# A change to a kernel

A Trainium2 kernel in raw Bass for eight cores. Each change is traced through the code before it is run; then its result is given, and at the end why.

## The inputs

From the reference program:

~~~python
kernel_name = 'mk_seq_preln_d1_jaxref_1024_0ae864'
def setup_inputs(seed: int = 0):
    np.random.seed(seed)
    _w = jnp.asarray
    def _L0_attn_setup():
        import jax, jax.numpy as jnp
        import numpy as np
        D_MODEL = 1024
        SCALE = float(np.sqrt(D_MODEL))
        key = jax.random.key(seed)
        k1, k2, k3 = jax.random.split(key, 3)
        input_data = jax.random.normal(k1, (4, 2048, D_MODEL), dtype=jnp.float32)
        qk = jax.random.normal(k2, (D_MODEL, D_MODEL), dtype=jnp.float32) / SCALE
        ov = jax.random.normal(k3, (D_MODEL, D_MODEL), dtype=jnp.float32) / SCALE
        return {'input_data': input_data, 'qk': qk, 'ov': ov}
    _L0_attn_in = _L0_attn_setup()
    def _L0_ffn_setup():
        import jax, jax.numpy as jnp
        import numpy as np
        from jax import lax
        DIM = 1024
        N_EXPERTS = 16
        TOPK = 4
        N_GROUPS = 4
        TOPK_GROUPS = 2
        ROUTE_SCALE = 1.0
        INTER = 512
        SHARED_INTER = 2 * INTER
        def _gate(x, gate_w):
            T = x.shape[0]
            logits = x @ gate_w.T
            scores = jax.nn.softmax(logits.astype(jnp.float32), axis=-1)
            original_scores = scores
            g = scores.reshape(T, N_GROUPS, N_EXPERTS // N_GROUPS)
            group_scores = g.max(axis=-1)
            _, gidx = lax.top_k(group_scores, TOPK_GROUPS)
            gmask = jnp.zeros_like(group_scores).at[jnp.arange(T)[:, None], gidx].set(1.0)
            masked = (g * gmask[..., None]).reshape(T, N_EXPERTS)
            _, indices = lax.top_k(masked, TOPK)
            weights = jnp.take_along_axis(original_scores, indices, axis=1)
            weights = weights * ROUTE_SCALE
            return (weights.astype(x.dtype), indices)
        key = jax.random.key(seed)
        ks = jax.random.split(key, 8)
        s = lambda fan_in: 1.0 / np.sqrt(fan_in)
        return {'x': jax.random.normal(ks[0], (2, 1024, DIM), dtype=jnp.float32), 'gate_w': jax.random.normal(ks[1], (N_EXPERTS, DIM), dtype=jnp.float32) * s(DIM), 'w1': jax.random.normal(ks[2], (N_EXPERTS, DIM, INTER), dtype=jnp.float32) * s(DIM), 'w2': jax.random.normal(ks[3], (N_EXPERTS, INTER, DIM), dtype=jnp.float32) * s(INTER), 'w3': jax.random.normal(ks[4], (N_EXPERTS, DIM, INTER), dtype=jnp.float32) * s(DIM), 'ws1': jax.random.normal(ks[5], (DIM, SHARED_INTER), dtype=jnp.float32) * s(DIM), 'ws2': jax.random.normal(ks[6], (SHARED_INTER, DIM), dtype=jnp.float32) * s(SHARED_INTER), 'ws3': jax.random.normal(ks[7], (DIM, SHARED_INTER), dtype=jnp.float32) * s(DIM)}
    _L0_ffn_in = _L0_ffn_setup()
    _d = {
        "L0_attn_input_data": _L0_attn_in["input_data"],
        "L0_attn_qk": _L0_attn_in["qk"],
        "L0_attn_ov": _L0_attn_in["ov"],
        "L0_ffn_gate_w": _L0_ffn_in["gate_w"],
        "L0_ffn_w1": _L0_ffn_in["w1"],
        "L0_ffn_w2": _L0_ffn_in["w2"],
        "L0_ffn_w3": _L0_ffn_in["w3"],
        "L0_ffn_ws1": _L0_ffn_in["ws1"],
        "L0_ffn_ws2": _L0_ffn_in["ws2"],
        "L0_ffn_ws3": _L0_ffn_in["ws3"],
    }
    _x0 = _d["L0_attn_input_data"]
    _d["L0_attn_input_data"] = jax.random.normal(jax.random.fold_in(jax.random.key(seed), 1), (2, 8192, 1024), dtype=_x0.dtype)
    del _x0
    return _d
~~~

## The kernel

This version passes the check below. Parts that the changes do not touch are left out, as marked.

~~~python
import contextlib
import numpy as np
import concourse.bass as bass
import concourse.mybir as mybir
from concourse.bass_utils import run_bass_kernel_spmd
F32 = mybir.dt.float32
BF16 = mybir.dt.bfloat16
I32 = mybir.dt.int32
U32 = mybir.dt.uint32
AF = mybir.ActivationFunctionType
ALU = mybir.AluOpType
AX = mybir.AxisListType
D = 1024
SEQ = 8192
NSLOT = 16
NT = NSLOT * 128
NPANEL = 8
PKT = 8
NEXP = 16
NEX2 = NEXP + 2
# ... lines 21 to 27 left out
NTILE = (TOPK * NT + NEXP * 127) // 128
NROW = NTILE * 128
NW = NEXP * 128
WCOL = 12288
CVW = 2048
# ... lines 33 to 37 left out
TAB = {}
# ... lines 39 to 43 left out
JOBS = []
for _p in range(NPANEL):
    for _m in range(2 * _p, NSLOT):
        JOBS.append((_p, _m))
# ... lines 48 to 66 stand in the diff
                order.append(("ftp", m))
            elif d == 5:
                order.append(("fov", m))
    for p in range(NPANEL):
        j0, n = FIRST[p], FIRST[p + 1] - FIRST[p]
        steps = max(n - 2, 3)
# ... lines 73 to 84 stand in the diff
                    nu += 1
            after(j)
    j = len(JOBS)
    order += [("ll", j - 1), ("pt", j - 1), ("pv", j - 2)]
    after(j)
    order.append(("pv", j - 1))
    for d in range(1, 6):
        after(j + d)
    return order
ORDER = attention_order()
SUSERS = [(what, k) for what, k in ORDER if what in ("qk", "fov")]
SUIX = {use: i for i, use in enumerate(SUSERS)}
class Once:
# ... lines 98 to 100 left out
    def wait_ge(self, sem, value):
        if value > self.got.get(sem.name, 0):
            self.eng.wait_ge(sem, value)
            self.got[sem.name] = value
def _bcast(ap, inner):
    return bass.AP(ap.tensor, ap.offset, [list(ap.ap[0]), list(ap.ap[1]), [0, inner]])
def b3(a, inner):
    return a.rearrange("p (a b) -> p a b", b=inner)
def build_program():
    nc = bass.Bass("TRN2", target_bir_lowering=False)
    x_seq = nc.dram_tensor("x_seq", [SEQ, D], F32, kind="ExternalInput").ap()
    x_own = nc.dram_tensor("x_own", [NSLOT, 128, D], F32, kind="ExternalInput").ap()
    maskd = nc.dram_tensor("mask", [128, 512], F32, kind="ExternalInput").ap()
    identd = nc.dram_tensor("ident", [128, 128], F32, kind="ExternalInput").ap()
    qk_img = nc.dram_tensor("qk_img", [128, 8 * D], F32, kind="ExternalInput").ap()
    ov_img = nc.dram_tensor("ov_img", [128, 8 * D], F32, kind="ExternalInput").ap()
    gwt_img = nc.dram_tensor("gwt_img", [128, 128], F32, kind="ExternalInput").ap()
# ... lines 118 to 125 stand in the diff
        def sem(name):
            return stk.enter_context(nc.semaphore(name))
        def sb(name, shape, dt, on=stk):
            return on.enter_context(nc.sbuf_tensor(name, shape, dt))
        def ps(name, shape, dt, on):
            return on.enter_context(nc.psum_tensor(name, shape, dt))
# ... lines 132 to 135 left out
        ACC = sb("ACC", [128, NSLOT * D], F32)
        IDB = sb("IDB", [128, 128], BF16)
        attn = contextlib.ExitStack()
        STG = sb("STG", [128, 3 * D], F32, attn)
        XOWNF = sb("XOWNF", [128, D], F32, attn)
        XLNBF = sb("XLNBF", [128, 2 * D], BF16, attn)
        MASKBB = sb("MASKBB", [128, 512], BF16, attn)
        def acc(m):
            return ACC[:, m * D:(m + 1) * D]
        def smc(c, n=1):
# ... lines 146 to 153 stand in the diff
        C_RSTD, C_NMR = 64, 80
        def lncell(lane, k):
            return smc(32 + 8 * lane + k)
        Q = sb("Q", [128, 8 * NT], BF16, attn)
        OVB = sb("OVB", [128, 8 * D], BF16, attn)
        KP = [sb(f"KP{i}", [128, 8 * 1024], BF16, attn) for i in range(2)]
# ... lines 160 to 174 stand in the diff
        q_mm, q_evv, q_eva = sem("q_mm"), sem("q_evv"), sem("q_eva")
        qk_done, mx_done, nm_step, nm_done = sem("qk_done"), sem("mx_done"), sem("nm_step"), sem("nm_done")
        al_done, ex_done, ll_done = sem("al_done"), sem("ex_done"), sem("ll_done")
        pt_done, pt_ev, pv_done, ac_done = sem("pt_done"), sem("pt_ev"), sem("pv_done"), sem("ac_done")
        f_in, f_rl, f_norm, f_mm, f_add = sem("f_in"), sem("f_rl"), sem("f_norm"), sem("f_mm"), sem("f_add")
        f_bn, f_tp, f_tev = sem("f_bn"), sem("f_tp"), sem("f_tev")
        def qsl(dch, lo, n):
            return Q[:, dch * NT + lo: dch * NT + lo + n]
        def kslice(buf, dch, lo, n):
# ... lines 184 to 201 stand in the diff
        def nresc(j):
# ... lines 203 to 220 stand in the diff
                if what == "qk":
                    w.wait_ge(ex_done, n + 1)
                else:
# ... lines 224 to 258 stand in the diff
                elif what == "fnorm":
# ... lines 260 to 266 stand in the diff
            g.dma_start(dst, src).then_inc(cv_done, 16)
        def att_vector(v):
            w = Once(v)
            w.wait_ge(consts_set, 4)
            def unit(u):
                lane = u % 2
                w.wait_ge(x_ld[u % 3], 16 * (u // 3 + 1))
                w.wait_ge(u_norm, u - 1)
                w.wait_ge(u_stat, 4 * u)
                v.bn_stats(BST[:, 0:6], stg(u)[:, 0:512]).then_inc(u_stat, 1)
                v.bn_stats(BST[:, 6:12], stg(u)[:, 512:1024]).then_inc(u_stat, 1)
                w.wait_ge(u_stat, 4 * u + 2)
# ... lines 279 to 284 stand in the diff
                S = PS_S[SUIX[("qk", j)] % 2]
                w.wait_ge(qk_done, j + 1)
                w.wait_ge(nm_done, j - 1)
# ... lines 288 to 291 left out
                else:
# ... lines 293 to 298 left out
                    w.wait_ge(ex_done, FIRST[p])
                    v.tensor_add(smc(C_NM + m), smc(C_NM + m), smc(C_TMD + par)).then_inc(nm_done, 1)
            def ll(j):
                p, m = JOBS[j]
# ... lines 303 to 305 left out
                else:
                    w.wait_ge(al_done, nresc(j))
                    w.wait_ge(ll_done, FIRST[p])
                    v.scalar_tensor_tensor(smc(C_LL + m), smc(C_LL + m), smc(C_ALPHA + j % 3),
                                           smc(C_RSUM + j % 2), ALU.mult, ALU.add).then_inc(ll_done, 1)
            def pv(j):
# ... lines 312 to 318 stand in the diff
                    v.scalar_tensor_tensor(acc(m), acc(m), smc(C_ALPHA + j % 3), PS_PV[:, :],
                                           ALU.mult, ALU.add).then_inc(ac_done, 1)
            def fnorm(m):
# ... lines 322 to 324 left out
            def fov(m):
                S = PS_S[SUIX[("fov", m)] % 2]
# ... lines 327 to 331 left out
                w.wait_ge(u_stat, 4 * NUNIT if m >= 14 else 0)
                v.bn_stats(FST[:, 0:6], acc(m)[:, 0:512]).then_inc(f_bn, 1)
                v.bn_stats(FST[:, 6:12], acc(m)[:, 512:1024]).then_inc(f_bn, 1)
                w.wait_ge(f_bn, 3 * m + 2)
                v.bn_aggr(MV[:, 2 * m: 2 * m + 2], FST[:, :]).then_inc(f_bn, 1)
# ... lines 337 to 346 stand in the diff
                elif what == "ll":
                    ll(k)
                elif what == "pv":
                    pv(k)
                elif what == "fnorm":
                    fnorm(k)
                elif what == "fov":
                    fov(k)
        def att_scalar(s):
            w = Once(s)
            w.wait_ge(consts_set, 4)
            def unit(u):
                lane = u % 2
                w.wait_ge(u_stat, 4 * u + 4)
                s.activation(lncell(lane, LNV), lncell(lane, VAR), AF.Ln,
                             bias=CONST[:, 2:3]).then_inc(u_scale, 1)
                w.wait_ge(u_scale, 3 * u + 1)
                s.activation(lncell(lane, RSTD), lncell(lane, LNV), AF.Exp,
                             scale=CONST[:, 1:2]).then_inc(u_scale, 1)
                w.wait_ge(u_scale, 3 * u + 2)
# ... lines 367 to 380 stand in the diff
                p, m = JOBS[j]
                par, ext = j % 2, width(j)
                S = PS_S[SUIX[("qk", j)] % 2]
# ... lines 384 to 394 left out
            def pt(j):
                w.wait_ge(pt_done, j + 1)
                w.wait_ge(pv_done, j - 2)
                s.copy(PTS[:, (j % 3) * 1024: (j % 3) * 1024 + width(j)],
                       PSPT[:, 0:width(j)]).then_inc(pt_ev, 1)
            def fnorm(m):
# ... lines 401 to 403 left out
                s.activation(FB, acc(m), AF.Identity, scale=smc(C_RL + m % 2)).then_inc(f_norm, 1)
            def ftp(m):
                w.wait_ge(f_tp, m + 1)
                w.wait_ge(f_mm, m)
                s.copy(FT, PSTP[:, :]).then_inc(f_tev, 1)
            for what, k in ORDER:
                if what == "unit":
                    unit(k)
# ... lines 412 to 418 stand in the diff
                elif what == "pt":
                    pt(k)
                elif what == "fnorm":
                    fnorm(k)
                elif what == "ftp":
                    ftp(k)
# ... lines 425 to 441 stand in the diff
                p, m = JOBS[j]
                k = SUIX[("qk", j)]
# ... lines 444 to 453 stand in the diff
                             start=True, stop=False)
                for bank in range(width(j) // 512):
                    for dch in range(8):
                        ins = t.matmul(S[:, bank * 512:(bank + 1) * 512], qsl(dch, m * 128, 128),
                                       kslice(p % 2, dch, bank * 512, 512),
                                       start=(dch == 0 and bank != mask_bank), stop=(dch == 7))
                ins.then_inc(qk_done, 1)
# ... lines 461 to 466 stand in the diff
                ins.then_inc(pt_done, 1)
            def pv(j):
                p, m = JOBS[j]
# ... lines 470 to 475 stand in the diff
                        ins = t.matmul(PS_PV[:, half * 512:(half + 1) * 512], PTS[:, lo: lo + 128],
                                       vslice(p % 2, kt, half * 512, 512),
                                       start=(kt == 0), stop=(kt == nkt - 1))
                ins.then_inc(pv_done, 1)
# ... lines 480 to 485 stand in the diff
                ins.then_inc(f_tp, 1)
            def fov(m):
                k = SUIX[("fov", m)]
                w.wait_ge(ovb_in, 16)
                w.wait_ge(f_tev, m + 1)
                s_free(w, k)
                for half in range(2):
                    for dch in range(8):
                        ins = t.matmul(PS_S[k % 2][:, half * 512:(half + 1) * 512],
                                       FT[:, dch * 128:(dch + 1) * 128],
                                       OVB[:, dch * D + half * 512: dch * D + (half + 1) * 512],
# ... lines 497 to 503 stand in the diff
                elif what == "pt":
                    pt(k)
                elif what == "pv":
                    pv(k)
                elif what == "ftp":
                    ftp(k)
                elif what == "fov":
# ... lines 511 to 517 left out
        pan.close()
        attn.close()
        SIL = sb("SIL", [128, 1024], F32)
        WBS = [sb(f"WBS{h}", [128, WCOL], BF16) for h in range(2)]
        XF = sb("XF", [128, 8 * NT], BF16)
        WB1 = sb("WB1", [128, WCOL], BF16)
        XIN = sb("XIN", [128, 4 * D], BF16)
        APRS = sb("APRS", [128, 4096], BF16)
        SCR = sb("SCR", [128, 2 * D], F32)
# ... lines 527 to 542 left out
        WIXF, EI, TRIF = SCR[:, 0:2 * NTILE], SCR[:, 1280:1280 + NTILE], SCR[:, D + 128:D + 256]
        XRL = WB1[:, 0:3 * D]
        HOTB, HOTJ, TOKV = XRL[:, 0:1024], XRL[:, 1024:1024 + 8 * NTILE], XRL[:, 1664:1664 + 16 * NTILE]
        GWF, POSF = SCR[:, D:D + 128], SCR[:, D:D + TOPK * NSLOT]
# ... lines 547 to 553 left out
        XT, AB, AT = SCRB[:, 0:2048], SCRB[:, 2048:3072], SCRB[:, 3072:4096]
        H1 = [ps(f"H1_{i}", [128, 512], F32, stk) for i in range(2)]
        H3 = [ps(f"H3_{i}", [128, 512], F32, stk) for i in range(2)]
        YP = ps("YP", [128, 1024], F32, stk)
        XTP = ps("XTP", [128, 1024], BF16, stk)
        low = contextlib.ExitStack()
        LOP = ps("LOP", [128, 1024], BF16, low)
        low.close()
        low = contextlib.ExitStack()
        RANK = ps("RANK", [128, 512], F32, low)
        low.close()
        ATP = ps("ATP", [128, 512], BF16, stk)
        SORT = RANK[:, 288:288 + 2 * NTILE]
        APR = [(APRS, XF)[g % 2][:, 0:4096] for g in range(4)]
        WB = [XF[:, 4096:4096 + WCOL], WB1[:, :], WBS[0][:, :], WBS[1][:, :]]
        YSB = [APRS[:, 0:4096].bitcast(F32), XF[:, 0:4096].bitcast(F32)]
        NG = 12
        def tab(name):
            at, n = TAB[name]
            return TABS[:, at:at + n]
        def spread(ap, *dims):
            return bass.AP(ap.tensor, ap.offset, [list(ap.ap[0])] + [list(d) for d in dims])
        def xrow(m):
            return XRL[:, (m % 3) * D:(m % 3 + 1) * D]
        def xfs(dch, m):
            at = (m // 4) * 4096 + dch * 512 + (m % 4) * 128
            return XF[:, at: at + 128]
        def scr(lane):
            return SCR[:, lane * D:(lane + 1) * D]
        def xlo(lane):
            return XLO[:, lane * D:(lane + 1) * D]
        def sil(k):
            return SIL[:, (k % 2) * 512:(k % 2) * 512 + 512]
        def xin(i):
            return XIN[:, (i % 4) * D:(i % 4 + 1) * D]
        def two(buf, i, n):
            return buf[:, (i % 2) * n:(i % 2) * n + n]
        def ys(i):
            return YSB[(i // 2) % 2][:, (i % 2) * D:(i % 2) * D + D]
# ... lines 593 to 599 stand in the diff
        g_mm, g_log = sem("g_mm"), sem("g_log")
        r_step, r_log, r_exp, r_sel = sem("r_step"), sem("r_log"), sem("r_exp"), sem("r_sel")
        r_rank, r_pos, r_wix = sem("r_rank"), sem("r_pos"), sem("r_wix")
        xn_out = [sem(f"xn_out{i}") for i in range(3)]
        hot_b, hot_j, tokv, sort_mm, tok_set = sem("hot_b"), sem("hot_j"), sem("tokv"), sem("sort_mm"), sem("tok_set")
        s_h1, s_h3, s_silu, s_mul = sem("s_h1"), sem("s_h3"), sem("s_silu"), sem("s_mul")
        s_y, z_ev = sem("s_y"), sem("z_ev")
        x_in = [sem(f"x_in{i}") for i in range(4)]
        w13_in = [sem(f"w13_in{i}") for i in range(4)]
        w2_in = [sem(f"w2_in{i}") for i in range(4)]
        x_tp, x_ev, h1_mm, h3_mm = sem("x_tp"), sem("x_ev"), sem("h1_mm"), sem("h3_mm")
        h_silu, h_mul, a_tp, a_ev = sem("h_silu"), sem("h_mul"), sem("a_tp"), sem("a_ev")
        y_mm, y_ev0, y_ev1 = sem("y_mm"), sem("y_ev0"), sem("y_ev1")
        y_out = [sem(f"y_out{i}") for i in range(4)]
        g_in, c_add = [sem(f"g_in{i}") for i in range(NG)], sem("c_add")
        o_out = [sem(f"o_out{i}") for i in range(4)]
        NHB = 32
        EARLY = 12
        def ffn_sync(s):
# ... lines 619 to 629 stand in the diff
            for i in range(NTILE):
                j = tile_of(i)
                s.wait_ge(y_ev0, i + 1)
# ... lines 633 to 637 left out
            for q in range(4):
                s.wait_ge(o_out[q], 16 * NSLOT // 4)
        def ffn_gpsimd(g):
# ... lines 641 to 648 stand in the diff
                    w.wait_ge(tok_set, 1)
                    for q in range(3):
                        w.wait_ge(xn_out[q], 16 * ((NSLOT - q + 2) // 3))
# ... lines 652 to 657 left out
            def weights(i, name):
                w.wait_ge(r_wix, 1)
                w.wait_ge(cv_done, 16 * NCONV)
                if i == 0:
                    w.wait_ge(s_h3, NHB)
                elif i == 1:
                    w.wait_ge(sort_mm, NSLOT)
                elif i < 4:
                    w.wait_ge(s_h3, NHB) if name == "w13" else w.wait_ge(s_y, 2 * NSLOT)
                elif name == "w13":
# ... lines 668 to 674 left out
                if name == "w13":
                    g.indirect_dma_start(WB[i % 4][:, 0:8192], None, wb13[0:NW, :], ix,
                                         bounds_check=last, oob_is_err=False).then_inc(w13_in[i % 4], 16)
                else:
                    g.indirect_dma_start(WB[i % 4][:, 8192:WCOL], None, wb2[0:NW, :], ix,
# ... lines 680 to 705 left out
        def ffn_vector(v):
            w = Once(v)
            rstd, nmr = smc(C_RSTD, NSLOT), smc(C_NMR, NSLOT)
            w.wait_ge(gw_in, 16)
# ... lines 710 to 712 left out
            w.wait_ge(tab_in, 32)
# ... lines 714 to 716 left out
            def split(m):
                lane = m % 2
                w.wait_ge(t_norm, m + 1)
                w.wait_ge(t_hi, m - 2)
                w.wait_ge(xn_out[m % 3], 16 * (m // 3))
                v.tensor_copy(xrow(m), scr(lane)).then_inc(t_split, 1)
                w.wait_ge(t_split, 2 * m + 1)
                w.wait_ge(g_mm, m - 1)
                v.tensor_sub(xlo(lane), scr(lane), xrow(m)).then_inc(t_split, 1)
# ... lines 726 to 757 left out
            step(v.reduce_max(rmax, b3(LOG[:, :], 16), axis=AX.X, negate=True))
            v.tensor_tensor(b3(LOG[:, :], 16), b3(LOG[:, :], 16), _bcast(rmax, 16), ALU.add).then_inc(r_log, 1)
            w.wait_ge(r_exp, 1)
            step(v.reduce_sum(rsum, b3(EXPS[:, :], 16), axis=AX.X))
            step(v.reciprocal(rsum, rsum))
            step(v.tensor_tensor(b3(GSC[:, :], 16), b3(EXPS[:, :], 16), _bcast(rsum, 16), ALU.mult))
            step(v.reduce_max(GMAX[:, :], b3(GSC[:, :], 4), axis=AX.X))
# ... lines 765 to 773 left out
            step(v.reduce_sum(GSEL[:, :], b3(WA, 4), axis=AX.X))
            step(v.tensor_scalar(GSEL[:, :], GSEL[:, :], 2.0, None, ALU.is_lt))
            step(v.tensor_tensor(b3(MS[:, :], 4), b3(GSC[:, :], 4), _bcast(GSEL[:, :], 4), ALU.mult))
# ... lines 777 to 788 left out
            for k in range(TOPK):
                i = v.tensor_tensor(b3(ONEHOT[:, k * GT:(k + 1) * GT], 16),
# ... lines 791 to 798 left out
            step(v.tensor_tensor(b3(WA, 16), _bcast(TOT, 16), spread(tab("j16"), (0, 16), (1, 16)), ALU.is_gt))
            step(v.reduce_sum(TE, b3(WA, 16), axis=AX.X))
            step(v.tensor_tensor(b3(WA, 16), b3(tab("lt16"), 16), spread(TE, (0, 16), (1, 16)), ALU.mult))
            step(v.reduce_sum(START, b3(WA, 16), axis=AX.X))
            step(v.tensor_tensor(END, START, TE, ALU.add))
            step(v.scalar_tensor_tensor(b3(WC, 16), spread(START, (0, NSLOT), (1, 16)), 128.0,
                                        b3(RANK[:, 0:GT], 16), ALU.mult, ALU.add))
# ... lines 806 to 848 left out
            step(v.tensor_tensor(b3(PROD[:, 0:TOPK * GT], GT), b3(ONEHOT[:, :], GT),
                                 spread(GSC[:, 0:1], (0, TOPK), (1, GT)), ALU.mult))
            step(v.reduce_sum(CK[:, :], b3(PROD[:, 0:TOPK * GT], 16), axis=AX.X))
            wrow, wsame = WIXF[:, 0:NTILE], WIXF[:, NTILE:2 * NTILE]
            step(v.tensor_tensor(b3(PROD[:, 0:16 * NTILE], 16), spread(END, (0, NTILE), (1, 16)),
                                 spread(tab("i128"), (1, NTILE), (0, 16)), ALU.is_le))
            step(v.reduce_sum(EI, b3(PROD[:, 0:16 * NTILE], 16), axis=AX.X))
# ... lines 856 to 899 left out
        def ffn_scalar(s):
# ... lines 901 to 907 left out
            def norm(m):
                lane = m % 2
# ... lines 910 to 912 left out
                s.activation(scr(lane), acc(m), AF.Identity, scale=rstd[:, m:m + 1],
                             bias=nmr[:, m:m + 1]).then_inc(t_norm, 1)
            def evac(m):
                at = (m // 4) * 4096
                w.wait_ge(t_hi, m + 1)
                s.copy(b3(XF[:, at:at + 4096], 512)[:, :, (m % 4) * 128:(m % 4 + 1) * 128],
                       b3(XTP[:, :], 128)).then_inc(t_hiev, 1)
# ... lines 920 to 934 left out
            def token_values(m):
                w.wait_ge(hot_j, m + 1)
                w.wait_ge(sort_mm, m - 1)
                w.wait_ge(tab_in, 32)
                src, dst = two(HOTJ, m, 4 * NTILE), b3(two(TOKV, m, 8 * NTILE), 2 * NTILE)
                s.activation(dst[:, :, 0:NTILE], b3(src, NTILE), AF.Identity, scale=tab("p")).then_inc(tokv, 1)
                s.activation(dst[:, :, NTILE:2 * NTILE], b3(src, NTILE), AF.Identity, scale=float(m)).then_inc(tokv, 1)
# ... lines 942 to 959 left out
        def ffn_tensor(t):
            w = Once(t)
            w.wait_ge(gw_split, 2)
            def tp(m):
                lane = m % 2
                w.wait_ge(t_split, 2 * m + 1)
                w.wait_ge(t_hiev, m)
                for dch in range(8):
                    i = t.transpose(XTP[:, dch * 128:(dch + 1) * 128],
                                    xrow(m)[:, dch * 128:(dch + 1) * 128], IDB[:, :])
                i.then_inc(t_hi, 1)
                w.wait_ge(t_split, 2 * m + 2)
                w.wait_ge(t_loev, m)
                for dch in range(8):
                    i = t.transpose(LOP[:, dch * 128:(dch + 1) * 128],
                                    xlo(lane)[:, dch * 128:(dch + 1) * 128], IDB[:, :])
                i.then_inc(t_lo, 1)
            def logits(m):
                lane = m % 2
# ... lines 979 to 982 left out
                for lo, goff in ((False, 0), (True, 0), (False, 128)):
                    for dch in range(8):
                        lhs = xlo(lane)[:, dch * 128:(dch + 1) * 128] if lo else xfs(dch, m)
                        i = t.matmul(YP[:, (m % 2) * 512:(m % 2) * 512 + 16], lhs,
                                     GW[:, goff + dch * 16: goff + (dch + 1) * 16],
                                     start=(n == 0), stop=(n == 23))
                        n += 1
                i.then_inc(g_mm, 1)
# ... lines 991 to 997 stand in the diff
                for ps_h, mm, off in ((H1[k % 2], s_h1, 0), (H3[k % 2], s_h3, 4096)):
                    for dch in range(8):
                        lo = off + dch * 512 + ich * 128
                        at = g * 4096 + dch * 512
                        i = t.matmul(ps_h[:, :], WBS[half][:, lo: lo + 128], XF[:, at: at + 512],
                                     start=(dch == 0), stop=(dch == 7))
                    i.then_inc(mm, 1)
            def shared_down(tt):
# ... lines 1006 to 1011 stand in the diff
                        lo = 8192 + (b % 4) * 1024 + h * 512
                        at = b * 512 + q * 128
                        i = t.matmul(YP[:, h * 512:(h + 1) * 512], APR[g][:, at: at + 128],
                                     WBS[b // 4][:, lo: lo + 512], start=(b == 0), stop=(b == 7))
# ... lines 1016 to 1029 left out
            for m in range(NSLOT):
                tp(m)
# ... lines 1032 to 1072 left out
            def tp_x(i):
                w.wait_ge(x_in[i % 4], 16 * (i // 4 + 1))
                w.wait_ge(x_ev, i)
                for dch in range(8):
                    ins = t.transpose(XTP[:, dch * 128:(dch + 1) * 128],
                                      xin(i)[:, dch * 128:(dch + 1) * 128], IDB[:, :])
                ins.then_inc(x_tp, 1)
            def tp_a(i):
# ... lines 1081 to 1083 left out
                for c in range(4):
                    ins = t.transpose(ATP[:, c * 128:(c + 1) * 128],
                                      two(AB, i, 512)[:, c * 128:(c + 1) * 128], IDB[:, :])
                ins.then_inc(a_tp, 1)
            def up(i):
# ... lines 1089 to 1094 left out
                for ps_h, mm, off in ((H1[i % 2], h1_mm, 0), (H3[i % 2], h3_mm, 4096)):
                    for dch in range(8):
                        ins = t.matmul(ps_h[:, :], two(XT, i, 1024)[:, dch * 128:(dch + 1) * 128],
                                       WB[i % 4][:, off + dch * 512: off + (dch + 1) * 512],
                                       start=(dch == 0), stop=(dch == 7))
                    ins.then_inc(mm, 1)
            def down(i):
# ... lines 1102 to 1104 left out
                for h, y_ev in ((0, y_ev0), (1, y_ev1)):
                    w.wait_ge(y_ev, i)
                    for c in range(4):
                        lo = 8192 + c * 1024 + h * 512
                        ins = t.matmul(YP[:, h * 512:(h + 1) * 512], two(AT, i, 512)[:, c * 128:(c + 1) * 128],
                                       WB[i % 4][:, lo: lo + 512], start=(c == 0), stop=(c == 3))
                    ins.then_inc(y_mm, 1)
# ... lines 1112 to 1128 left out
def _img_km(M, r):
    R_, C = M.shape
    assert R_ == r * 128
    return np.ascontiguousarray(M.reshape(r, 128, C).transpose(1, 0, 2))
_CACHED = []
def _get_nc():
    if not _CACHED:
        _CACHED.append(build_program())
    return _CACHED[0]
def kernel(L0_attn_input_data, L0_attn_qk, L0_attn_ov, L0_ffn_gate_w,
           L0_ffn_w1, L0_ffn_w2, L0_ffn_w3, L0_ffn_ws1, L0_ffn_ws2, L0_ffn_ws3):
    x = np.ascontiguousarray(np.asarray(L0_attn_input_data, dtype=np.float32))
    qk = np.asarray(L0_attn_qk, dtype=np.float32)
    ov = np.asarray(L0_attn_ov, dtype=np.float32)
    gw = np.asarray(L0_ffn_gate_w, dtype=np.float32)
    w1 = np.asarray(L0_ffn_w1, dtype=np.float32)
    w2 = np.asarray(L0_ffn_w2, dtype=np.float32)
    w3 = np.asarray(L0_ffn_w3, dtype=np.float32)
# ... lines 1147 to 1153 stand in the diff
    gt = [w3[e] for e in range(NEXP)] + [ws3[:, h * INTER:(h + 1) * INTER] for h in range(2)]
    dn = [w2[e] for e in range(NEXP)] + [ws2[h * INTER:(h + 1) * INTER, :] for h in range(2)]
    w_i = np.stack([np.concatenate([_img_km(u, 8).reshape(128, 4096), _img_km(v, 8).reshape(128, 4096),
                                    _img_km(d, 4).reshape(128, 4096)], 1) for u, v, d in zip(up, gt, dn)])
    ident = np.eye(128, dtype=np.float32)
    tab = np.zeros((128, NTAB), np.float32)
    def put(name, rows):
        at, n = TAB[name]
        tab[:, at:at + n] = rows
    put("i128", np.arange(128))
    put("j16", np.arange(16) * 128)
    put("p", np.arange(128)[:, None])
    put("lt4", (np.arange(4)[None, :] < np.arange(4)[:, None]).reshape(-1))
    put("lt16", (np.arange(16)[None, :] < np.arange(16)[:, None]).reshape(-1))
    put("tri", np.arange(128)[:, None] < np.arange(128)[None, :])
    in_maps = []
    for c in range(8):
        b, c4 = c // 4, c % 4
        xb = np.ascontiguousarray(x[b])
        xo = np.ascontiguousarray(xb.reshape(64, 128, D)[c4::4])
        jj = np.arange(512)[None, :]
        ii = np.arange(128)[:, None]
        mask = np.where(jj <= ii + 128 * c4, 0.0, -BIG).astype(np.float32)
        in_maps.append({
            "x_seq": xb, "x_own": xo, "mask": mask, "ident": ident,
            "qk_img": qk_i, "ov_img": ov_i, "gwt_img": gwt_i,
            "w_img": w_i, "tabs": tab,
# ... lines 1181 to 1183 left out
    out = np.empty((2, SEQ, D), dtype=np.float32)
    for c in range(8):
        b, c4 = c // 4, c % 4
        out[b].reshape(64, 128, D)[c4::4] = res.results[c]["out"]
    return out
~~~

## The check

Each version is built for the chip and then run in the instruction-level simulator with its race detector on. The run must end, and the outputs must be finite and agree with the reference within bounds. A version can fail by a data race, a semaphore race, a deadlock, NaN or inf, wrong values, a read of memory that it has not written, or a refusal by the build. The simulator fills memory that was never written with NaN and refuses most reads of bytes that still belong to an earlier tile.

## Change 1, to the kernel above

~~~diff
--- before.py
+++ after.py
@@ -48,19 +48,32 @@
 FIRST = [next(j for j, (p, m) in enumerate(JOBS) if p == q) for q in range(NPANEL)] + [len(JOBS)]
 NUNIT = NSLOT + NPANEL * PKT
 NQ = 32
-NCONV = NEX2 * WCOL // CVW
-NCONV_ATT = 92
+NCONV = NEXP * WCOL // CVW
+NCONV_ATT = 64
+UNITS = [("own", k) for k in range(4)]
+for _k in range(4):
+    UNITS += [("own", 4 + _k), ("key", 2 * _k), ("key", 2 * _k + 1)]
+NFRONT = len(UNITS)
+UNITS += [("own", _k) for _k in range(8, NSLOT)] + [("key", _k) for _k in range(PKT, NPANEL * PKT)]
+UIX = {use: n for n, use in enumerate(UNITS)}
+def finish_at(m):
+    return FIRST[m // 2] + m % 2 if m >= 2 else 14 + m
 def attention_order():
-    order = [("unit", u) for u in range(5)]
-    nu = 5
-    for g in range(NQ):
+    order = [("unit", 0), ("unit", 1), ("tp", 0), ("unit", 2), ("tp", 1), ("unit", 3), ("tp", 2)]
+    for n in range(4, NFRONT):
+        order += [("unit", n), ("tp", n - 1)]
+        if 5 <= n < 13:
+            order.append(("q", n - 5))
+    order.append(("tp", NFRONT - 1))
+    nu = NFRONT
+    for g in range(8, 16):
         order.append(("q", g))
-        while nu < 5 + (19 * (g + 1)) // NQ:
+        if g % 2:
             order.append(("unit", nu))
             nu += 1
     def after(j):
         for m in range(NSLOT):
-            d = j - (FIRST[m // 2] + m % 2)
+            d = j - finish_at(m)
             if d == 3:
                 order.append(("fnorm", m))
             elif d == 4:
@@ -73,12 +86,20 @@
         for i in range(n):
             j = j0 + i
             order.append(("qk", j))
+            if p == 0 and 1 <= i < 9:
+                order.append(("q", 14 + 2 * i))
             if j >= 1:
                 order.append(("ll", j - 1))
                 order.append(("pt", j - 1))
             if j >= 2:
                 order.append(("pv", j - 2))
-            if p < NPANEL - 1 and i >= 1:
+            if p == 0:
+                if 1 <= i < 9:
+                    order.append(("q", 15 + 2 * i))
+                if i < 12:
+                    order.append(("unit", nu))
+                    nu += 1
+            elif p < NPANEL - 1 and i >= 1:
                 want = NSLOT + (p + 1) * PKT + min((PKT * i + steps - 1) // steps, PKT)
                 while nu < want:
                     order.append(("unit", nu))
@@ -118,8 +139,8 @@
     w_img = nc.dram_tensor("w_img", [NEX2, 128, WCOL], F32, kind="ExternalInput").ap()
     tabs = nc.dram_tensor("tabs", [128, NTAB], F32, kind="ExternalInput").ap()
     out_d = nc.dram_tensor("out", [NSLOT, 128, D], F32, kind="ExternalOutput").ap()
-    wb13 = nc.dram_tensor("wb13", [NEX2 * 128, 8192], BF16).ap()
-    wb2 = nc.dram_tensor("wb2", [NEX2 * 128, 4096], BF16).ap()
+    wb13 = nc.dram_tensor("wb13", [NEXP * 128, 8192], BF16).ap()
+    wb2 = nc.dram_tensor("wb2", [NEXP * 128, 4096], BF16).ap()
     xn_d = nc.dram_tensor("xn_d", [NT, D], BF16).ap()
     ys_d = nc.dram_tensor("ys_d", [NROW, D], F32).ap()
     with contextlib.ExitStack() as stk:
@@ -146,8 +167,6 @@
             return SM[:, c:c + n]
         def stg(i):
             return STG[:, (i % 3) * D:((i % 3) + 1) * D]
-        def xlnb(lane):
-            return XLNBF[:, lane * D:(lane + 1) * D]
         C_NM, C_LL = 0, 16
         MEAN, VAR, NMEAN, LNV, RSTD, NMR = range(6)
         C_NRM, C_TMD, C_ALPHA, C_RSUM, C_RL = 48, 52, 54, 57, 59
@@ -160,15 +179,22 @@
         VP = [sb(f"VP{i}", [128, 8 * 1024], BF16, attn) for i in range(2)]
         PBF = sb("PBF", [128, 2048], BF16, attn)
         PTS = sb("PTS", [128, 3072], BF16, attn)
-        XLNT, QKB = KP[1], VP[1]
+        QKB = OVB
+        XLNT = ACC[:, 12 * D:16 * D].bitcast(BF16)
+        ROWS = ACC[:, 10 * D:12 * D].bitcast(BF16)
         FB, FT = XLNBF[:, 0:D], XLNBF[:, D:2 * D]
         pan = contextlib.ExitStack()
         PS_S = [ps("PS_SE", [128, 1024], F32, pan), ps("PS_SO", [128, 1024], F32, pan)]
         PS_PV = ps("PS_PV", [128, 1024], F32, pan)
         PSPT = ps("PSPT", [128, 1024], BF16, pan)
+        alias = contextlib.ExitStack()
+        PSQ = ps("PSQ", [128, 512], F32, alias)
+        alias.close()
         PSTP = ps("PSTP", [128, 1024], BF16, pan)
         consts_set, cv_done = sem("consts_set"), sem("cv_done")
-        idb_in, mask_in, ovb_in, qkb_in = sem("idb_in"), sem("mask_in"), sem("ovb_in"), sem("qkb_in")
+        idb_in, mask_in, ovb_in = sem("idb_in"), sem("mask_in"), sem("ovb_in")
+        qkb_in = [sem(f"qkb_in{i}") for i in range(4)]
+        o_tp, o_ev = sem("o_tp"), sem("o_ev")
         x_ld = [sem(f"x_ld{i}") for i in range(3)]
         u_stat, u_scale, u_norm = sem("u_stat"), sem("u_scale"), sem("u_norm")
         xt_in = [sem(f"xt_in{i}") for i in range(8)]
@@ -184,18 +210,20 @@
             return KP[buf][:, dch * 1024 + lo: dch * 1024 + lo + n]
         def vslice(buf, kt, lo, n):
             return VP[buf][:, kt * 1024 + lo: kt * 1024 + lo + n]
-        def unit_row(u):
-            if u < NSLOT:
-                return vslice(0, u % 8, 0, 1024)
-            g = u - NSLOT
-            return vslice((g // PKT) % 2, g % PKT, 0, 1024)
-        def unit_cols(u):
-            if u < NSLOT:
-                at = ((u // 4) % 2) * 4096
-                return b3(XLNT[:, at: at + 4096], 512)[:, :, (u % 4) * 128:(u % 4 + 1) * 128]
-            g = u - NSLOT
-            kt = g % PKT
-            return b3(KP[(g // PKT) % 2][:, :], 1024)[:, :, kt * 128:(kt + 1) * 128]
+        def unit_row(n):
+            kind, k = UNITS[n]
+            if kind == "own":
+                return ROWS[:, (k % 4) * D:(k % 4 + 1) * D]
+            return vslice((k // PKT) % 2, k % PKT, 0, 1024)
+        def unit_cols(n):
+            kind, k = UNITS[n]
+            if kind == "own":
+                at = ((k // 4) % 2) * 4096
+                return b3(XLNT[:, at: at + 4096], 512)[:, :, (k % 4) * 128:(k % 4 + 1) * 128]
+            kt = k % PKT
+            return b3(KP[(k // PKT) % 2][:, :], 1024)[:, :, kt * 128:(kt + 1) * 128]
+        def q_out(g):
+            return PS_PV[:, (g % 2) * 512:(g % 2) * 512 + 512] if g < 16 else PSQ[:, :]
         def width(j):
             p, m = JOBS[j]
             return 512 if m == 2 * p else 1024
@@ -203,18 +231,18 @@
             return max(j + 1 - FIRST[1], 0)
         def last_job(m):
             return FIRST[m // 2] + m % 2
-        def transposed(w, u):
-            w.wait_ge(xt_in[u % 8], 16 * (u // 8 + 1))
-        def cols_free(w, u):
-            if u < NSLOT:
-                if u >= 8:
-                    w.wait_ge(q_mm, 8 * (u // 4 - 1))
-                return
-            p = (u - NSLOT) // PKT
-            if p == 1:
-                w.wait_ge(q_mm, NQ)
-            if p >= 2:
-                w.wait_ge(qk_done, FIRST[p - 1])
+        def transposed(w, n):
+            if n < NFRONT:
+                w.wait_ge(o_ev, n + 1)
+            else:
+                w.wait_ge(xt_in[n % 8], 16 * ((n - NFRONT) // 8 + 1))
+        def cols_free(w, n):
+            kind, k = UNITS[n]
+            if kind == "own":
+                if k >= 8:
+                    w.wait_ge(q_mm, 8 * (k // 4 - 1))
+            elif k >= 2 * PKT:
+                w.wait_ge(qk_done, FIRST[k // PKT - 1])
         def s_free(w, k):
             if k >= 2:
                 what, n = SUSERS[k - 2]
@@ -224,35 +252,38 @@
                     w.wait_ge(f_add, n + 1)
         def att_sync(s):
             w = Once(s)
-            def transpose(u):
-                w.wait_ge(u_norm, u + 1)
-                cols_free(w, u)
-                s.dma_start_transpose(unit_cols(u), unit_row(u)).then_inc(xt_in[u % 8], 16)
-            for u in range(NUNIT + 3):
-                if u >= 3:
-                    transpose(u - 3)
-                if u < NUNIT:
-                    src = x_own[u] if u < NSLOT else x_seq[(u - NSLOT) * 128:(u - NSLOT + 1) * 128, :]
-                    s.dma_start(stg(u), src).then_inc(x_ld[u % 3], 16)
+            def transpose(n):
+                w.wait_ge(u_norm, n + 1)
+                cols_free(w, n)
+                if n >= NFRONT + 8:
+                    transposed(w, n - 8)
+                s.dma_start_transpose(unit_cols(n), unit_row(n)).then_inc(xt_in[n % 8], 16)
+            for n in range(NUNIT + 3):
+                if NFRONT <= n - 3:
+                    transpose(n - 3)
+                if n < NUNIT:
+                    kind, k = UNITS[n]
+                    w.wait_ge(u_norm, n - 2)
+                    src = x_own[k] if kind == "own" else x_seq[k * 128:(k + 1) * 128, :]
+                    s.dma_start(stg(n), src).then_inc(x_ld[n % 3], 16)
         def att_gpsimd(g):
             g.memset(SM[:, :], 0.0).then_inc(consts_set, 1)
             g.memset(CONST[:, 0:1], 1.0 / 32.0).then_inc(consts_set, 1)
             g.memset(CONST[:, 1:2], -0.5).then_inc(consts_set, 1)
             g.memset(CONST[:, 2:3], EPS).then_inc(consts_set, 1)
             g.dma_start(IDB[:, :], identd).then_inc(idb_in, 16)
-            g.dma_start(QKB[:, :], qk_img).then_inc(qkb_in, 16)
+            for q in range(4):
+                cols = slice(q * 2048, (q + 1) * 2048)
+                g.dma_start(QKB[:, cols], qk_img[:, cols]).then_inc(qkb_in[q], 16)
             g.dma_start(MASKBB[:, :], maskd).then_inc(mask_in, 16)
-            g.dma_start(OVB[:, :], ov_img).then_inc(ovb_in, 16)
             w = Once(g)
             c = 0
             for what, k in ORDER:
-                if what == "q":
-                    if k % 3 == 2 and c < 8:
-                        w.wait_ge(q_mm, k + 1)
-                        convert(g, c)
-                        c += 1
+                if (what, k) == ("q", NQ - 1):
+                    w.wait_ge(q_mm, NQ)
+                    g.dma_start(OVB[:, :], ov_img).then_inc(ovb_in, 16)
                 elif what == "qk":
-                    while c < NCONV_ATT and (c - 8) * len(JOBS) < (k + 1) * (NCONV_ATT - 8):
+                    while c < NCONV_ATT and c * (len(JOBS) - FIRST[1]) < (k + 1 - FIRST[1]) * NCONV_ATT:
                         w.wait_ge(qk_done, k + 1)
                         convert(g, c)
                         c += 1
@@ -260,7 +291,7 @@
                     w.wait_ge(f_add, k)
                     g.dma_start(XOWNF[:, :], x_own[k]).then_inc(f_in, 16)
         def convert(g, c):
-            n, lo = (NEXP + c // 6) % NEX2, (c % 6) * CVW
+            n, lo = c // 6, (c % 6) * CVW
             src = w_img[n][:, lo: lo + CVW]
             rows = slice(n * 128, (n + 1) * 128)
             dst = wb13[rows, lo: lo + CVW] if lo < 8192 else wb2[rows, lo - 8192: lo - 8192 + CVW]
@@ -279,6 +310,9 @@
                 v.bn_aggr(SM[:, 32 + 8 * lane: 34 + 8 * lane], BST[:, :]).then_inc(u_stat, 1)
                 w.wait_ge(u_stat, 4 * u + 3)
                 v.tensor_scalar(lncell(lane, NMEAN), lncell(lane, MEAN), -1.0, None, ALU.mult).then_inc(u_stat, 1)
+            def tp(n):
+                w.wait_ge(o_tp, n + 1)
+                v.tensor_copy(unit_cols(n), b3([PSTP, PSPT][n % 2][:, :], 128)).then_inc(o_ev, 1)
             def softmax(j):
                 p, m = JOBS[j]
                 par, ext = j % 2, width(j)
@@ -312,7 +346,8 @@
                 p, m = JOBS[j]
                 w.wait_ge(pv_done, j + 1)
                 if p == 0:
-                    w.wait_ge(q_evv, NQ // 2)
+                    if m >= 10:
+                        w.wait_ge(q_mm, NQ)
                     v.tensor_copy(acc(m), PS_PV[:, :]).then_inc(ac_done, 1)
                 else:
                     w.wait_ge(ac_done, FIRST[p])
@@ -337,10 +372,12 @@
             for what, k in ORDER:
                 if what == "unit":
                     unit(k)
+                elif what == "tp":
+                    tp(k)
                 elif what == "q":
                     if k % 2:
                         w.wait_ge(q_mm, k + 1)
-                        v.tensor_scalar(qsl(k % 8, (k // 8) * 512, 512), PS_PV[:, 512:1024],
+                        v.tensor_scalar(qsl(k % 8, (k // 8) * 512, 512), q_out(k),
                                         CONST[:, 0:1], None, ALU.mult).then_inc(q_evv, 1)
                 elif what == "qk":
                     softmax(k)
@@ -367,14 +404,14 @@
                 s.activation(lncell(lane, NMR), lncell(lane, RSTD), AF.Identity,
                              scale=lncell(lane, NMEAN)).then_inc(u_scale, 1)
                 w.wait_ge(u_scale, 3 * u + 3)
-                if 8 <= u < 24:
-                    transposed(w, u - 8)
-                if u >= NSLOT:
-                    p = (u - NSLOT) // PKT
-                    if p == 1:
-                        w.wait_ge(q_mm, NQ)
-                    if p >= 2:
-                        w.wait_ge(pv_done, FIRST[p - 1])
+                kind, k = UNITS[u]
+                if kind == "own":
+                    if k >= 8:
+                        transposed(w, UIX[("own", k - 4)])
+                    elif k >= 4:
+                        w.wait_ge(o_tp, UIX[("own", k - 4)] + 1)
+                elif k >= 2 * PKT:
+                    w.wait_ge(pv_done, FIRST[k // PKT - 1])
                 s.activation(unit_row(u), stg(u), AF.Identity, scale=lncell(lane, RSTD),
                              bias=lncell(lane, NMR)).then_inc(u_norm, 1)
             def softmax(j):
@@ -412,7 +449,7 @@
                 elif what == "q":
                     if k % 2 == 0:
                         w.wait_ge(q_mm, k + 1)
-                        s.activation(qsl(k % 8, (k // 8) * 512, 512), PS_PV[:, 0:512], AF.Identity,
+                        s.activation(qsl(k % 8, (k // 8) * 512, 512), q_out(k), AF.Identity,
                                      scale=CONST[:, 0:1]).then_inc(q_eva, 1)
                 elif what == "qk":
                     softmax(k)
@@ -425,17 +462,27 @@
         def att_tensor(t):
             w = Once(t)
             w.wait_ge(idb_in, 16)
+            def tp(n):
+                w.wait_ge(u_norm, n + 1)
+                w.wait_ge(o_ev, n - 1)
+                for dch in range(8):
+                    ins = t.transpose([PSTP, PSPT][n % 2][:, dch * 128:(dch + 1) * 128],
+                                      unit_row(n)[:, dch * 128:(dch + 1) * 128], IDB[:, :])
+                ins.then_inc(o_tp, 1)
             def qproj(g):
                 sg, ech = g // 8, g % 8
-                w.wait_ge(qkb_in, 16)
-                for u in range(4 * sg, 4 * sg + 4):
-                    transposed(w, u)
-                if g >= 2:
+                w.wait_ge(qkb_in[ech // 2], 16)
+                for k in range(4 * sg, 4 * sg + 4):
+                    transposed(w, UIX[("own", k)])
+                if 2 <= g < 16:
                     w.wait_ge(q_evv if g % 2 else q_eva, g // 2)
+                elif g == 16:
+                    w.wait_ge(o_ev, NFRONT)
+                elif g > 16:
+                    w.wait_ge(q_eva if g % 2 else q_evv, (g + 1) // 2)
                 for dch in range(8):
                     at = (sg % 2) * 4096 + dch * 512
-                    ins = t.matmul(PS_PV[:, (g % 2) * 512:(g % 2) * 512 + 512],
-                                   QKB[:, dch * D + ech * 128: dch * D + (ech + 1) * 128],
+                    ins = t.matmul(q_out(g), QKB[:, ech * D + dch * 128: ech * D + (dch + 1) * 128],
                                    XLNT[:, at: at + 512], start=(dch == 0), stop=(dch == 7))
                 ins.then_inc(q_mm, 1)
             def qk(j):
@@ -444,10 +491,10 @@
                 S = PS_S[k % 2]
                 mask_bank = m - 2 * p if m - 2 * p < 2 else None
                 w.wait_ge(mask_in, 16)
-                w.wait_ge(q_evv, NQ // 2)
-                w.wait_ge(q_eva, NQ // 2)
-                for u in range(NSLOT + p * PKT, NSLOT + (p + 1) * PKT):
-                    transposed(w, u)
+                w.wait_ge(q_evv, 4 * (m // 4 + 1))
+                w.wait_ge(q_eva, 4 * (m // 4 + 1))
+                for kt in range(p * PKT, (p + 1) * PKT):
+                    transposed(w, UIX[("key", kt)])
                 s_free(w, k)
                 if mask_bank is not None:
                     t.matmul(S[:, mask_bank * 512:(mask_bank + 1) * 512], IDB[:, :], MASKBB[:, :],
@@ -461,6 +508,7 @@
             def pt(j):
                 w.wait_ge(ex_done, j + 1)
                 w.wait_ge(pt_ev, j)
+                w.wait_ge(o_ev, NFRONT)
                 for kt in range(width(j) // 128):
                     lo = (j % 2) * 1024 + kt * 128
                     ins = t.transpose(PSPT[:, kt * 128:(kt + 1) * 128], PBF[:, lo: lo + 128], IDB[:, :])
@@ -470,6 +518,8 @@
                 nkt = width(j) // 128
                 w.wait_ge(pt_ev, j + 1)
                 w.wait_ge(ac_done, j)
+                w.wait_ge(q_evv, 8)
+                w.wait_ge(q_eva, 8)
                 for kt in range(nkt):
                     for half in range(2):
                         lo = (j % 3) * 1024 + kt * 128
@@ -480,6 +530,7 @@
             def ftp(m):
                 w.wait_ge(f_norm, m + 1)
                 w.wait_ge(f_tev, m)
+                w.wait_ge(q_evv, NQ // 2)
                 for dch in range(8):
                     ins = t.transpose(PSTP[:, dch * 128:(dch + 1) * 128],
                                       FB[:, dch * 128:(dch + 1) * 128], IDB[:, :])
@@ -497,7 +548,9 @@
                                        start=(dch == 0), stop=(dch == 7))
                 ins.then_inc(f_mm, 1)
             for what, k in ORDER:
-                if what == "q":
+                if what == "tp":
+                    tp(k)
+                elif what == "q":
                     qproj(k)
                 elif what == "qk":
                     qk(k)
@@ -593,7 +646,8 @@
         def gbuf(n):
             b = n % NG
             return WBS[b // 6][:, (b % 6) * 2 * D:(b % 6 + 1) * 2 * D].bitcast(F32)
-        gw_in, tab_in, sw_in = sem("gw_in"), sem("tab_in"), [sem("sw_in0"), sem("sw_in1")]
+        gw_in, tab_in = sem("gw_in"), sem("tab_in")
+        s13_in, s2_in = [sem("s13_in0"), sem("s13_in1")], [sem("s2_in0"), sem("s2_in1")]
         gw_split, t_const = sem("gw_split"), sem("t_const")
         t_ln, t_norm, t_split = sem("t_ln"), sem("t_norm"), sem("t_split")
         t_hi, t_hiev, t_lo, t_loev = sem("t_hi"), sem("t_hiev"), sem("t_lo"), sem("t_loev")
@@ -619,11 +673,6 @@
             s.dma_start(GWF, gwt_img).then_inc(gw_in, 16)
             s.dma_start(TABS[:, :], tabs[:, 0:NTAB - 128]).then_inc(tab_in, 16)
             s.dma_start(TRIF, tabs[:, NTAB - 128:NTAB]).then_inc(tab_in, 16)
-            s.wait_ge(cv_done, 16 * 12)
-            for h in range(2):
-                n = NEXP + h
-                s.dma_start(WBS[h][:, 0:8192], wb13[n * 128:(n + 1) * 128, :]).then_inc(sw_in[h], 16)
-                s.dma_start(WBS[h][:, 8192:WCOL], wb2[n * 128:(n + 1) * 128, :]).then_inc(sw_in[h], 16)
             for m in range(NSLOT):
                 s.wait_ge(t_split, 2 * m + 1)
                 s.dma_start(xn_d[m * 128:(m + 1) * 128, :], xrow(m)).then_inc(xn_out[m % 3], 16)
@@ -641,8 +690,12 @@
             w = Once(g)
             last = g.to_reg(NW - 1)
             g.memset(ONES[:, :], 1.0).then_inc(t_const, 1)
+            for h in range(2):
+                g.dma_start(WBS[h][:, 0:8192], w_img[NEXP + h][:, 0:8192]).then_inc(s13_in[h], 16)
+            for h in range(2):
+                g.dma_start(WBS[h][:, 8192:WCOL], w_img[NEXP + h][:, 8192:WCOL]).then_inc(s2_in[h], 16)
             for c in range(NCONV_ATT, NCONV):
-                w.wait_ge(t_norm, c - NCONV_ATT + 1)
+                w.wait_ge(t_norm, (c - NCONV_ATT) // 2 + 1)
                 convert(g, c)
             def rows(i):
                 if i == 0:
@@ -991,7 +1044,7 @@
             def shared_up(k):
                 g, b = k // 8, k % 8
                 half, ich = b // 4, b % 4
-                w.wait_ge(sw_in[half], 32)
+                w.wait_ge(s13_in[half], 16)
                 w.wait_ge(t_hiev, 4 * g + 4)
                 w.wait_ge(s_silu, k - 1)
                 w.wait_ge(s_mul, k - 1)
@@ -1006,6 +1059,8 @@
                 g, q = tt // 4, tt % 4
                 w.wait_ge(g_log, NSLOT)
                 w.wait_ge(s_mul, 8 * g + 8)
+                w.wait_ge(s2_in[0], 16)
+                w.wait_ge(s2_in[1], 16)
                 for h in range(2):
                     w.wait_ge(z_ev, 2 * (tt - 1) + h + 1)
                     for b in range(8):
@@ -1147,7 +1202,7 @@
     ws1 = np.asarray(L0_ffn_ws1, dtype=np.float32)
     ws2 = np.asarray(L0_ffn_ws2, dtype=np.float32)
     ws3 = np.asarray(L0_ffn_ws3, dtype=np.float32)
-    qk_i = _img_km(qk, 8).reshape(128, 8 * D)
+    qk_i = np.ascontiguousarray(_img_km(qk, 8).reshape(128, 8, 8, 128).transpose(0, 2, 1, 3)).reshape(128, 8 * D)
     ov_i = _img_km(ov, 8).reshape(128, 8 * D)
     gwt_i = _img_km(np.ascontiguousarray(gw.T), 8).reshape(128, 128)
     up = [w1[e] for e in range(NEXP)] + [ws1[:, h * INTER:(h + 1) * INTER] for h in range(2)]
~~~

### Trace

1. The diff, hunk by hunk.
   - Constants: `NCONV` is 16·12288/2048 = 96 and `NCONV_ATT` is 64. `UNITS` interleaves own and key tiles, and `NFRONT` = 4+12 = 16.
   - `attention_order`: front units get `tp`; q16..q31 move into panel 0; slots 0 and 1 finish at jobs 14 and 15.
   - DRAM: `wb13` and `wb2` shrink to 16 experts.
   - SBUF: `QKB` becomes `OVB`, `XLNT` becomes ACC columns 12D..16D, and `ROWS` becomes 10D..12D.
   - PSUM: `PSQ` shares a bank with `PSTP`. New semaphores are `o_tp`, `o_ev` and four `qkb_in`.
   - Helpers, sync, gpsimd, vector, scalar and tensor waits are rewritten for the new unit order.
   - FFN: shared weights are cast straight from `w_img` by gpsimd (`s13_in`, `s2_in`).
   - Host: `qk_img` is regrouped by output chunk.

2. Unit numbering. Own 0..3 are n = 0..3. Own 4..7 are n = 4, 7, 10, 13. Keys 0..7 are n = 5, 6, 8, 9, 11, 12, 14, 15. Own 8..15 are n = 16..23, and key k ≥ 8 is n = k+16, ending at 79. The order emits 0..15 in front, 16..19 at odd q9..q15, and 20..31 in panel 0 with `i < 12`. Panel 1 starts at `want` ≥ 16+2·8 = 32, so no unit is skipped or repeated.

3. Front transposes: can a PSUM tile be overwritten before it is copied? Tensor `tp(n)` waits `u_norm` n+1 and `o_ev` n−1, so the copy of n−2, the last user of the same tile, has finished. Vector `tp(n)` waits `o_tp` n+1. The two tiles are separate 2 KiB banks (1024 bf16 each). The transpose output is bf16, and VectorE may read any dtype from PSUM, per the Trainium skill's PSUM page. Source and destination are both [128, 8, 128].

4. Does the front interlock lock up? Tensor q0 follows `tp(4)` and needs `o_ev` 4. Vector reaches `tp(3)` after unit 4, which of `u_norm` needs only 3. Scalar unit 4 (own 4) waits `o_tp` 1, its q0 copy follows unit 5, and unit 7 (own 5) waits `o_tp` 2. Sync load n waits `u_norm` n−2, which is unit n−3 finished, so load 6 needs `u_norm` 4. Each wait points to something earlier in ORDER.

5. `ROWS` reuse. Own 4..7 wait `o_tp` of own k−4, the PE read. Own 8 waits `transposed(UIX[("own", 4)])`, that is `o_ev` 5, which follows `o_tp` 5. Own 12 waits `xt_in[0]` ≥ 16, the DMA read of own 8. All four rows are covered.

6. `XLNT` halves. Own 8..11 overwrite half 0, and sync waits `q_mm` 8, after q0..q7. Own 12..15 overwrite half 1 after `q_mm` 16. q16 waits n = 16..19 on `xt_in[0..3]`; q24, at i = 5, waits n = 20..23, emitted at i = 0..3. Sync's load 25 sits before transpose 23 and needs `u_norm` 23, also satisfied before i = 5.

7. Can ACC receive attention results while it still holds `XLNT` or `ROWS`? Vector `pv` for m ≥ 10 first waits `q_mm` 32. Tensor had waited for all own transposes before those products, so both the row reads and the column reads are over. acc(0..9) do not overlap. pv(10) stands at i = 12 and q31 at i = 8, so this wait cannot stall the queue that must feed it.

8. `xt_in` sharing. n = 16..23 use eight semaphores once each. From n = 24, `transposed(w, n - 8)` makes sync wait for the full earlier 16 before adding another, so two DMAs never fill one semaphore together. All transposing DMAs are issued from sync, so there is one crossbar stream.

9. Projection PSUM. g = 2..15 alternate PS_PV halves: g = 3 waits `q_evv` 1 and g = 2 waits `q_eva` 1. g = 16 takes PSQ after `o_ev` 16. g = 17 needs `q_eva` 9 (evens through 16), and g = 18 needs `q_evv` 9 (odds through 17). g = 31 needs `q_eva` 16. The first `pv` waits 8 and 8, meaning q0..q15 left PS_PV. `pt` waits `o_ev` 16 for PSPT. `ftp` waits `q_evv` 16, so q31 has been read from PSQ.

10. Q readiness. Job m waits 4·(m//4+1) of each evacuation counter. m = 4 needs q0..q15; m = 8 needs q16..q23, emitted by i = 4; m = 12 needs q24..q31, emitted by i = 8. On scalar at i = 1, softmax(1) precedes the q16 copy; tensor issues qk(1) and q16 before anything that needs that copy.

11. Keys. Panel 0 keys use KP[0]/VP[0], panel 1 uses KP[1]/VP[1]; XLNT and QKB no longer live there, so dropping the `q_mm` waits leaves first writes. k ≥ 16 waits `qk_done` and `pv_done` FIRST[p−1], 16 for p = 2. In ORDER pv(15) stands at i = 1 of panel 1, before those units.

12. `QKB` in OVB. Four casting DMAs of 2048 columns; ech uses columns ech·1024, quarter ech//2, matching `qkb_in[ech // 2]`. The host transposes (p, dch, ech, 128) to (p, ech, dch, 128), matching `ech * D + dch * 128`. OVB is reloaded after `q_mm` 32, and `fov` waits `ovb_in` 16.

13. Late finish of slots 0 and 1. fnorm falls at j = 17, 18, 19, 20 for m = 0..3. At j = 19 the order is fov(0), ftp(1), fnorm(2). Is the two-deep `C_RL` safe now? Vector fov(0) needs the product of FT, hence fnorm(0) done, and it precedes fnorm(2). Some fnorm lines are left out; their waits cannot be read.

14. Conversion. Of 72 jobs, 56 follow FIRST[1]. At k = 15 the test is 0 < 0; at k = 71 it admits c up to 63. Then c = 64..95 wait `t_norm` 1..16. The last n is 15, inside 16 blocks, and the only printed wait, 16·96, is the total.

15. FFN shared weights. WBS[0:8192] and the rest are loaded by gpsimd, the casting queue. `shared_up` waits `s13_in[half]`, `shared_down` both `s2_in`. Refill of WBS waits `s_h3` 32 and `s_y` 32. Sync's earlier loads waited only on `cv_done`, which did not protect SBUF; the separation from attention lies in left-out lines 511 to 517. Later converts wait only on scalar norms, so gpsimd is not caught in a cycle in the printed lines.

16. Allocation. PSQ closes before PSTP opens, so they take the same bank, and total banks stay 4+2+1+1. SBUF does not grow. Printed semaphores stay below the 256 on the core, of which some are reserved.

17. Weighing. No fault was found. The riskiest new access is acc(10..15) written over `ROWS`/`XLNT`, closed by `w.wait_ge(q_mm, NQ)`; next is PSQ over PSTP, closed by `w.wait_ge(o_ev, NFRONT)`. The remaining doubt is in left-out lines. The version is expected to pass.

Verdict before the run: it passes the check (chance of passing: 86 in 100).

### Result

The version passed the check. It also gave the right result on a Trainium2 chip.

## Why change 1 passed

A near version deadlocked:

~~~text
DeadlockException: Deadlock detected!
simulate(): machine quiescent with 5 timeline(s) still parked — deadlock:
  Core 0: DVE waits for PE, PE waits for ACT, ACT waits for DVE.
  Core 0: DVE is stuck at I-727 (EventSemaphore, just before kernel.py:322): qk_done (Sem128) is 0 and must be >= 1. PE I-3976 (Matmult, kernel.py:504) would add 1, but comes 9 instructions after I-3967, where PE is stuck; 71 more instructions would add to it.
[cut]
~~~

From that version to this one:

~~~diff
--- before.py
+++ after.py
@@ -494,6 +494,6 @@
                 w.wait_ge(q_evv, 4 * (m // 4 + 1))
                 w.wait_ge(q_eva, 4 * (m // 4 + 1))
-                for k in range(p * PKT, (p + 1) * PKT):
-                    transposed(w, UIX[("key", k)])
+                for kt in range(p * PKT, (p + 1) * PKT):
+                    transposed(w, UIX[("key", kt)])
                 s_free(w, k)
                 if mask_bank is not None:
~~~

The near version broke it in the key loop in `qk`. There `k = SUIX[("qk", j)]` is the index of the score buffer's user, and `s_free(w, k)` needs that value after the loop. Naming the loop variable `kt` in `for kt in range(p * PKT, (p + 1) * PKT):` keeps it. For job 0, `k` stays 0, `if k >= 2:` is false, and nothing is waited for.

The near version loops with `k`. By Python's rule a loop variable keeps its last value, so `k` is 7 when job 0 reaches `s_free`. `SUSERS[k - 2]` is then entry 5. The first `fov` comes only at job 19, so entry 5 is job 5's `qk`, and PE waits for `ex_done` 6.

ACT cannot produce that while DVE waits for `qk_done` 1, and that count comes from the matmul behind PE's wait. The message prints this ring. The nine instructions after I-3967, up to and including I-3976, are one mask matmul and eight `dch` matmuls of a 512-wide job. The 71 further incrementers plus this one make the 72 jobs. The printed part of the message does not name the semaphore PE waits on, but the code does: the wait directly before the mask matmul is `w.wait_ge(ex_done, n + 1)` in `s_free`, which is where I-3967 stands.

The passing version also ran right on a chip; no chip run of the near version is shown.

The trace in hindsight. Steps 7, 9 and 10 carried the forecast: the ACC reuse, the PSUM handovers and the Q readiness, and their counts hold. What the near run exposes went untested: step 11 covered the keys without looking at the loop in `qk` or the `k` that `s_free` takes afterwards, so the pass was reached without closing that place. Steps 13 and 15 leaned on left-out lines (the `C_RL` waits in `fnorm`, the separation of attention from FFN); the check and the chip run show no fault on the runs made.

To carry over. When a rewritten wait loop stands between a name's assignment and its later use, check that the loop variable does not rebind that name; here a reused `k` turned the first job's absent buffer wait into a wait on job 5.
